# A change to a kernel

A Trainium2 kernel in Tile for eight cores. Each change is traced through the code before it is run; then its result is given, and at the end why.

## The kernel

This version passes the check below.

~~~python
import numpy as np
import ml_dtypes
import concourse.bass as bass
from concourse import mybir
BF = mybir.dt.bfloat16
F32 = mybir.dt.float32
ACT = mybir.ActivationFunctionType
ALU = mybir.AluOpType
AX = mybir.AxisListType
NB = 4
H = 8
EPS_LN = 1e-5
SAFE_HI, SAFE_LO = 1e25, 1e-25
EPS_QK = 128 * 1e-6
class Op:
    def __init__(self, eng, us, need=(), make=None, take=(), give=(), loose=False, small=0.0):
        self.eng, self.us, self.need, self.make, self.take, self.give, self.loose, self.small = eng, us, need, make, take, give, loose, small
class Planner:
    HOP = 0.22
    EASE = 0.02
    MULG = [0, 1, 0, 0, 0, 1, 0, 0]
    SQA = [0, 0, 0, 0, 0, 0, 1, 1]
    SQQ = [0, 0, 0, 0, 1, 1, 0, 1]
    MULG2 = [1, 0, 0, 1, 1, 1, 1, 1]
    CCG = [0, 0, 0, 1, 0, 0, 0, 0]
    OWA = [0, 1, 1, 0, 0, 0, 0, 0, 1, 0, 1, 1, 1, 0, 1, 1]
    HA = [1, 0, 0, 0]
    H2A = [0, 1, 1, 1]
    LATE = [0, 0, 1, 1]
    TICK, PHASE = 3.4133, 1.84
    PRIO = [-16, -7.8, 7.0, 35.6, -14.6, -14.5, -6.6, -2.7, 0.5, -5.4, -25.5, 8.4, -1.2, 3.7, 6.2, -19.5, -7.4, -4.6, -2.5, 12.4, 30.3, -6.5, -9.4, 15.5, -22.6, 4.8, -2.3, 6.2, -9.5, 2.4, 13.3, 2.4, 43.5, -0.6, 6.3, 2.5, 27.6, -16.5, -23.6, 6.8, 6.7, 13.2, -15.5, 1.6, 6.4, 45.5, -102.6, 27.3, 8.5, 12.6, 18.5, -46.6, 3.8, 4.7, 6.2, 11.5, 15.4, 66.3, -8.6, 8.5, 19.4, -56.7, -15.5, 11.6, 22.5, 36.4, 0.8, 8.7, 10.2, 14.5, -1.4, 6.4, 11.5, 1.4, -5.7, 5.5, 24.6, 5.5, 41.4, -22.2, 8.7, -7.8, 31.5, 2.4, 44.3, 5.4, 39.5, 21.4, 55.3, -16.5, 18.6, 2.5, 25.4, 0.8, 24.7, 35.2, 1.5, -8.6, -1.5, 10.4, -30.7, -23.5, 36.6, -10.5, 142.4, 4.8, 3.7, 47.2, 5.5, 0.4, 14.3, -53.1, 3.5, -4.8, 11.5, 11.2]
    CAP = {"bk": 5, "zz": 3, "raw": 5, "sq": 4, "cs": 2, "rot": 6, "rb": 4, "pt": 4, "ow": 2, "hid": 3}
    def __init__(self):
        self.free = {"P": 4.0, "A": 3.0, "V": 5.0, "G": 1.0}
        self.done = {"x0": (4.5, "X"), "x1": (6.5, "X"), "wv": (8.0, "X")}
        self.cols = {}
        self.back = {t: [(0.0, None)] * n for t, n in self.CAP.items()}
    def start(self, op):
        t = self.free[op.eng]
        for k in op.need:
            if k not in self.done:
                return None
            end, eng = self.done[k]
            t = max(t, end + (self.HOP if eng != op.eng else 0.0))
        for tag in set(op.take):
            n = op.take.count(tag)
            if len(self.back[tag]) < n:
                return None
            t = max(t, sorted(self.back[tag])[n - 1][0] + self.HOP)
        return t
    def pe(self, t, op):
        t += op.small
        left = (op.us - op.small) * 1950
        warm = lambda i: self.cols.get(i, 0) >= 3300
        while left > 1e-6:
            i = int((t + self.PHASE) // self.TICK)
            rate = 1200 if not warm(i - 1) else 1950 if warm(i - 2) else 2400
            n = min(left, max(1.0, ((i + 1) * self.TICK - self.PHASE - t) * rate))
            self.cols[i] = self.cols.get(i, 0) + n
            left -= n
            t += n / rate
        return t
    def run(self, threads):
        live = []
        for rank, g in threads:
            op = next(g, None)
            if op is not None:
                live.append([rank, g, op, None])
        while live:
            best = None
            for th in live:
                op = th[2]
                t = self.start(op)
                if t is not None and th[3] is not None and th[3][1] != op.eng:
                    t = max(t, th[3][0] + self.HOP)
                elif t is not None and th[3] is not None:
                    t = max(t, th[3][0])
                if t is not None and (best is None or t + self.EASE * th[0] < best[0]):
                    best = (t + self.EASE * th[0], t, th)
            assert best is not None, [(th[0], th[2].eng, th[2].need, th[2].take) for th in live]
            _, t, th = best
            op = th[2]
            end = self.pe(t, op) if op.eng == "P" else t + op.us
            self.free[op.eng] = end
            for tag in op.take:
                self.back[tag].sort()
                self.back[tag].pop(0)
            for tag in op.give:
                self.back[tag].append((end, None))
            try:
                th[2] = next(th[1])
                th[3] = (end, op.eng) if not th[2].loose else None
            except StopIteration:
                live.remove(th)
            if op.make is not None:
                self.done[op.make] = (end, op.eng)
def input_shard_spec():
    ax = ("core_a", "core_b", "hbm")
    return {"L0_attn_x": (ax, None, None), "L0_c": (ax, None)}
def _consts():
    pos = np.arange(256, dtype=np.float64)[None, :]
    freq = 1250.0 ** (-np.arange(64, dtype=np.float64) / 64)[:, None]
    rad = pos * freq
    cos = np.tile(np.cos(rad), (2, 1))
    sin = np.tile(np.sin(rad), (2, 1))
    ident = np.eye(128)
    i = np.arange(128)
    neg = np.where(i[None, :] < i[:, None], -1e30, 0.0)
    half = np.zeros((128, 2))
    half[:64, 0] = 1
    half[64:, 1] = 1
    ones = np.ones((128, 128))
    big = np.concatenate([cos, sin, ident, neg, ones, half], axis=1)
    sel = np.zeros((128, 4, 128))
    for k in range(4):
        for a in range(2):
            sel[2 * k + a, k, 64 * a : 64 * a + 64] = 1
    both = sel.reshape(128, 512)
    exact = np.zeros((128, 640))
    for h in range(4):
        exact[h, 128 * h : 128 * h + 128] = 1
    exact[:, 512:640] = np.where(i[None, :] > i[:, None], -1e30, 0.0)
    return [a.astype(ml_dtypes.bfloat16) for a in (big, both, exact)]
def kernel(tc, ins, outs):
    nc = tc.nc
    x_d, c_d = ins["L0_attn_x"], ins["L0_c"]
    out_d = outs[0]
    big_np, sel_np, exact_np = _consts()
    big_d = nc.inline_tensor(big_np, name="k_big")
    sel_d = nc.inline_tensor(sel_np, name="k_sel")
    exact_d = nc.inline_tensor(exact_np, name="k_exact")
    CW = big_np.shape[1]
    from contextlib import ExitStack
    with ExitStack() as es:
        cp = es.enter_context(tc.sbuf_pool(name="const", bufs=1))
        wp = es.enter_context(tc.sbuf_pool(name="work", bufs=2))
        pp = es.enter_context(tc.psum_pool(name="ps", bufs=1))
        def ps(name, dt=F32, tag="bk"):
            return pp.tile([128, 512 if dt == F32 else 1024], dt, name=name, tag=tag, bufs=Planner.CAP[tag])
        c_sb = cp.tile([4, 128], BF, name="c_sb")
        nc.sync.dma_start(out=c_sb[:], in_=c_d[:, :])
        big = cp.tile([128, CW], BF, name="big")
        nc.scalar.dma_start(out=big[:], in_=big_d[:, :])
        x_sb = cp.tile([128, 8, 128], BF, name="x_sb")
        xs = x_d[:, :, :].rearrange("b (p t) c -> p b (t c)", t=2)
        nc.sync.dma_start(out=x_sb[:, 0:2, :].rearrange("p (b t) c -> p b (t c)", t=2), in_=xs[:, 0:1])
        wmod = cp.tile([128, 768], BF, name="wmod")
        nc.sync.dma_start(out=wmod[:], in_=ins["L0_wmod"][:, :])
        wraw = cp.tile([128, 2, 1024], BF, name="wraw")
        nc.scalar.dma_start(out=wraw[:, 0, :], in_=ins["L0_attn_wq"][:, :, :].rearrange("m h d -> m (h d)"))
        nc.sync.dma_start(out=wraw[:, 1, :], in_=ins["L0_attn_wk"][:, :, :].rearrange("m h d -> m (h d)"))
        nc.sync.dma_start(out=x_sb[:, 2:8, :].rearrange("p (b t) c -> p b (t c)", t=2), in_=xs[:, 1:4])
        wv = cp.tile([128, 1024], BF, name="wv")
        nc.sync.dma_start(out=wv[:], in_=ins["L0_attn_wv"][:, :, :].rearrange("m h d -> m (h d)"))
        wo = cp.tile([128, 8, 128], BF, name="wo")
        nc.sync.dma_start(out=wo[:], in_=ins["L0_attn_wo"][:, :, :].rearrange("h d m -> d h m"))
        sel8 = cp.tile([128, 512], BF, name="sel8")
        nc.sync.dma_start(out=sel8[:], in_=sel_d[:, :])
        b1r = cp.tile([32, 128], BF, name="b1r")
        nc.sync.dma_start(out=b1r[:], in_=ins["L0_ffn_b1"][:, :].rearrange("e (t p) -> (e t) p", p=128))
        wr = cp.tile([128, 8], BF, name="wr")
        nc.sync.dma_start(out=wr[:], in_=ins["L0_ffn_Wr"][:, :])
        br = cp.tile([1, 8], BF, name="br")
        nc.sync.dma_start(out=br[:], in_=ins["L0_ffn_br"][None, :])
        b2 = cp.tile([8, 128], BF, name="b2")
        nc.sync.dma_start(out=b2[:], in_=ins["L0_ffn_b2"][:, :])
        w1 = cp.tile([128, 8, 512], BF, name="w1")
        w2 = cp.tile([128, 32, 128], BF, name="w2")
        w1_d = ins["L0_ffn_W1"][:, :, :].rearrange("e c f -> c e f")
        w2_d = ins["L0_ffn_W2"][:, :, :].rearrange("e (t p) c -> p (e t) c", p=128)
        for g in range(2):
            nc.sync.dma_start(out=w1[:, 4 * g : 4 * g + 4, :], in_=w1_d[:, 4 * g : 4 * g + 4, :])
            nc.sync.dma_start(out=w2[:, 16 * g : 16 * g + 16, :], in_=w2_d[:, 16 * g : 16 * g + 16, :])
        cos = big[:, 0:256]
        sin = big[:, 256:512]
        ident = big[:, 512:640]
        neg = big[:, 640:768]
        ones = big[:, 768:896]
        half = big[:, 896:898]
        eps_ln = cp.tile([128, 1], F32, name="eps_ln")
        nc.vector.memset(eps_ln[:], EPS_LN)
        eps_qk = cp.tile([128, 1], F32, name="eps_qk")
        nc.vector.memset(eps_qk[:], EPS_QK)
        NS = mybir.DependencyInfo(mybir.DependencyClass.NoSync, mybir.DependencyReason.DATA)
        phase = {"gate": None, "insts": [], "on": True}
        def act_t(*args, **kw):
            i = nc.scalar.activation(*args, **kw)
            if not phase["on"]:
                return i
            phase["insts"].append(i.ins)
            if phase["gate"] is not None:
                tc.add_manual_dep(i.ins, phase["gate"].name, NS, reason="table phase")
            return i
        def table_phase(name):
            g = nc.scalar.preload_act_table_set(name)
            for i in phase["insts"]:
                tc.add_manual_dep(g.ins, i.name, NS, reason="table phase")
            if phase["gate"] is not None:
                tc.add_manual_dep(g.ins, phase["gate"].name, NS, reason="table phase")
            phase["gate"], phase["insts"] = g.ins, []
        table_phase("natural_log_exp_and_others")
        psc = ps("psc", BF)
        nc.tensor.transpose(psc[:, 0:4], c_sb[:], ident[0:4, 0:4])
        th = cp.tile([128, 4], F32, name="th")
        nc.vector.tensor_scalar_max(th[:], psc[:, 0:4], -80.0)
        act_t(th[:], th[:], ACT.Exp, scale=-1.0)
        nc.vector.tensor_scalar_add(th[:], th[:], 1.0)
        nc.vector.reciprocal(th[:], th[:])
        sT = cp.tile([128, 4], BF, name="sT")
        nc.vector.tensor_tensor(sT[:], th[:], psc[:, 0:4], op=ALU.mult)
        psm = ps("psm")
        for j in range(6):
            nc.tensor.matmul(psm[:, 4 * j : 4 * j + 4], lhsT=wmod[:, 128 * j : 128 * j + 128], rhs=sT[:], start=True, stop=True)
        modT = cp.tile([128, 6, 4], F32, name="modT")
        nc.vector.tensor_copy(modT[:].rearrange("p a b -> p (a b)"), psm[:, 0:24])
        for j in (1, 4):
            nc.vector.tensor_scalar_add(modT[:, j, :], modT[:, j, :], 1.0)
        wqk = cp.tile([128, 2, 4, 2, 2, 64], BF, name="wqk")
        for s in range(2):
            src = wraw[:, s, :].rearrange("m (p a e f) -> m e p a f", p=4, a=2, e=2)
            for e in range(2):
                nc.vector.tensor_copy(wqk[:, s, :, e, :, :], src[:, e])
        wvo = cp.tile([128, 1024], BF, name="wvo")
        gate = cp.tile([128, 3, 4, 128], F32, name="gate")
        b1T = cp.tile([128, 32], F32, name="b1T")
        def setup2():
            yield Op("P", 0.5, need=["wv"], take=["bk"])
            psv = ps("psv", BF)
            for h in range(8):
                nc.tensor.transpose(psv[:, 128 * h : 128 * h + 128], wv[:, 128 * h : 128 * h + 128], ident)
            yield Op("V", 1.07, give=["bk"])
            wvT = cp.tile([128, 8, 128], BF, name="wvT")
            nc.vector.tensor_copy(wvT[:].rearrange("p h m -> p (h m)"), psv[:])
            for q in range(2):
                yield Op("P", 0.26, take=["bk"])
                psw = ps("psw")
                for i in range(4):
                    nc.tensor.matmul(psw[:, 128 * i : 128 * i + 128], lhsT=wvT[:, 4 * q + i, :], rhs=wo[:, 4 * q + i, :], start=True, stop=True)
                yield Op("A", 0.48, give=["bk"], make=("wvo", q))
                nc.scalar.copy(wvo[:, 512 * q : 512 * q + 512], psw[:])
        def setup3():
            yield Op("V", 0.7)
            g = cp.tile([128, 3, 4], F32, name="g_c")
            gn = cp.tile([128, 2, 4], F32, name="g_n")
            gm = cp.tile([128, 2, 4], F32, name="g_m")
            src = modT[:, 2:6:3, :]
            nc.vector.tensor_scalar_max(g[:, 0:2], src, 0.25)
            nc.vector.tensor_scalar_min(gn[:], src, -0.25)
            nc.vector.tensor_scalar(gm[:], src, 0.0, None, op0=ALU.is_ge)
            nc.vector.tensor_tensor(g[:, 0:2], g[:, 0:2], gn[:], op=ALU.subtract)
            nc.vector.tensor_tensor(g[:, 0:2], g[:, 0:2], gm[:], op=ALU.mult)
            nc.vector.tensor_tensor(g[:, 0:2], g[:, 0:2], gn[:], op=ALU.add)
            nc.vector.reciprocal(g[:, 2, :], g[:, 1, :])
            ghi = cp.tile([128, 3, 4], BF, name="g_hi")
            nc.vector.tensor_copy(ghi[:], g[:])
            glo = cp.tile([128, 3, 4], BF, name="g_lo")
            nc.vector.tensor_tensor(glo[:], g[:], ghi[:], op=ALU.subtract)
            for j in range(3):
                yield Op("P", 0.55, take=["bk"])
                psg = ps("psg")
                for b in range(4):
                    for n, part in enumerate((ghi, glo)):
                        nc.tensor.matmul(psg[:, b * 128 : b * 128 + 128], lhsT=part[:, j, b : b + 1].to_broadcast([128, 128]), rhs=ident, start=(n == 0), stop=(n == 1))
                yield Op("A", 0.48, give=["bk"], make=("gate", j))
                nc.scalar.copy(gate[:, j].rearrange("p b c -> p (b c)"), psg[:])
            yield Op("P", 0.1, take=["zz"])
            psb = ps("psb", BF, tag="zz")
            nc.tensor.transpose(psb[:, 0:32], b1r[:], ident[0:32, 0:32])
            yield Op("V", 0.1, give=["zz"], make="b1T")
            nc.vector.tensor_copy(b1T[:], psb[:, 0:32])
        def norm(src, b, name, newton=False):
            yield Op("V", 0.75)
            st = wp.tile([128, 2, 6], F32, name=name + "_st")
            ag = wp.tile([128, 2, 2], F32, name=name + "_ag")
            for t in range(2):
                nc.vector.bn_stats(st[:, t, :], src(t))
                nc.vector.bn_aggr(ag[:, t, :], st[:, t, :])
            ln = wp.tile([128, 2], F32, name=name + "_ln")
            rs = wp.tile([128, 2], F32, name=name + "_rs")
            if newton:
                yield from rsqrt_dve(rs[:], ag[:, :, 1], 2, EPS_LN)
            else:
                yield Op("A", 0.45)
                act_t(ln[:], ag[:, :, 1], ACT.Ln, bias=eps_ln[:])
                act_t(rs[:], ln[:], ACT.Exp, scale=-0.5)
            return ag, rs
        def norm_T(src, ag, rs, b, jscale, jbias, dst, name, make, act):
            yield Op("V", 0.48)
            xn = wp.tile([128, 2, 128], BF, name=name)
            for t in range(2):
                nc.vector.tensor_scalar(xn[:, t, :], src(t), ag[:, t, 0:1], rs[:, t : t + 1], op0=ALU.subtract, op1=ALU.mult)
            yield Op("P", 0.13, take=["zz"])
            pst = ps("psT", BF, tag="zz")
            for t in range(2):
                nc.tensor.transpose(pst[:, 128 * t : 128 * t + 128], xn[:, t, :], ident)
            yield Op("A" if act else "V", 0.3 if act else 0.38, give=["zz"], make=make)
            pst_t = pst[:, 0:256].rearrange("c (t p) -> c t p", t=2)
            if act:
                nc.scalar.activation(dst, pst_t, ACT.Identity, scale=modT[:, jscale, b : b + 1], bias=modT[:, jbias, b : b + 1])
            else:
                nc.vector.tensor_scalar(dst, pst_t, modT[:, jscale, b : b + 1], modT[:, jbias, b : b + 1], op0=ALU.mult, op1=ALU.add)
        def rsqrt_dve(dst, src, n, eps):
            I32 = mybir.dt.int32
            yield Op("V", 0.55)
            xe = wp.tile([128, n], F32, name="nw_x", tag="nw_x%d" % n)
            nc.vector.tensor_scalar_add(xe[:], src, eps)
            hb = wp.tile([128, n], I32, name="nw_h", tag="nw_h%d" % n)
            nc.vector.tensor_scalar(hb[:], xe[:].bitcast(I32), 1, None, op0=ALU.logical_shift_right)
            y = wp.tile([128, n], F32, name="nw_y", tag="nw_y%d" % n)
            nc.vector.tensor_scalar(y[:].bitcast(I32), hb[:], -1.0, float(0x5F3759DF), op0=ALU.mult, op1=ALU.add)
            t = wp.tile([128, n], F32, name="nw_t", tag="nw_t%d" % n)
            for k in range(2):
                yield Op("V", 0.6)
                nc.vector.tensor_tensor(t[:], y[:], y[:], op=ALU.mult)
                nc.vector.scalar_tensor_tensor(t[:], xe[:], -0.5, t[:], op0=ALU.mult, op1=ALU.mult)
                nc.vector.scalar_tensor_tensor(dst if k == 1 else y[:], t[:], 1.5, y[:], op0=ALU.add, op1=ALU.mult)
        x1 = cp.tile([128, 8, 128], F32, name="x1")
        x1r = cp.tile([128, 8, 128], F32, name="x1r")
        h2T = cp.tile([128, 4, 256], BF, name="h2T")
        wgt = cp.tile([128, 8, 8], F32, name="wgt")
        wgtT = cp.tile([8, 8, 128], BF, name="wgtT")
        S = {}
        rTs = [cp.tile([128, 256], BF, name="rT%d" % i) for i in range(2)]
        rls = cp.tile([128, 64], F32, name="rls")
        pt1s = [cp.tile([128, 2, 2, 256], BF, name="pt1_%d" % i) for i in range(4)]
        for rT_ in rTs:
            nc.gpsimd.memset(rT_[:], 0.0)
        for pt1 in pt1s:
            nc.gpsimd.memset(pt1[:, :, :, 0:128], 0.0)
        def stage_h(b):
            src = lambda t: x_sb[:, 2 * b + t, :]
            yield Op("V", 0.0, need=["x%d" % min(b, 1)] + ([("y", 1)] if b == 3 else []))
            ag, rs = yield from norm(src, b, "ln1")
            hT = wp.tile([128, 256], BF, name="hT", bufs=4)
            qk = wp.tile([128, 4, 2, 2, 256], BF, name="qk", bufs=3)
            v = wp.tile([128, 2, 8, 128], BF, name="v", bufs=3)
            S[b] = dict(hT=hT, qk=qk, v=v)
            yield from norm_T(src, ag, rs, b, 1, 0, hT[:].rearrange("c (p t) -> c t p", t=2), "xa", ("hT", b), Planner.HA[b])
        def t_proj(u, pl):
            b, hf = U[u]
            p = 2 * hf + pl
            R = S.setdefault((u, pl), {})
            pqs = []
            for s in range(2):
                yield Op("P", 0.26, need=[("hT", b)], take=["bk"])
                pq = ps("pq")
                pqs.append(pq)
                for e in range(2):
                    nc.tensor.matmul(pq[:, e * 256 : e * 256 + 256], lhsT=wqk[:, s, p, e].rearrange("m a f -> m (a f)"), rhs=S[b]["hT"][:], start=True, stop=True)
            for s in range(2):
                yield Op("A", 0.48, take=["raw"] if s == 0 else [], give=["bk"], make=("raw", u, pl, s))
                if s == 0:
                    R["raw"] = wp.tile([128, 2, 2, 256], BF, name="raw", bufs=5)
                nc.scalar.copy(R["raw"][:, s].rearrange("p e t -> p (e t)"), pqs[s][:])
        def t_sq(u, pl):
            R = S.setdefault((u, pl), {})
            act = Planner.SQQ[u]
            yield Op("A" if act else "G", 0.52 if act else 1.11, need=[("raw", u, pl, 0)], take=["sq"], make=("sq", u, pl, 0))
            raw = R["raw"]
            R["sq"] = sq = wp.tile([128, 2, 2, 256], BF, name="sq", bufs=4)
            if act:
                nc.scalar.activation(sq[:, 0].rearrange("p e t -> p (e t)"), raw[:, 0].rearrange("p e t -> p (e t)"), ACT.Square)
            else:
                nc.gpsimd.tensor_tensor(sq[:, 0], raw[:, 0], raw[:, 0], op=ALU.mult)
            act = Planner.SQA[u]
            yield Op("A" if act else "G", 0.52 if act else 1.11, need=[("raw", u, pl, 1)], make=("sq", u, pl, 1))
            if act:
                nc.scalar.activation(sq[:, 1].rearrange("p e t -> p (e t)"), raw[:, 1].rearrange("p e t -> p (e t)"), ACT.Square)
            else:
                nc.gpsimd.tensor_tensor(sq[:, 1], raw[:, 1], raw[:, 1], op=ALU.mult)
        def t_rope(u, pl):
            R = S.setdefault((u, pl), {})
            pool = pl == 1 and Planner.CCG[u]
            yield Op("G" if pool else "V", 2.07 if pool else 0.6, need=[("raw", u, pl, 0), ("raw", u, pl, 1)], take=["cs"], make=("cc", u, pl))
            rv = R["raw"][:].rearrange("p s e t -> p (s e) t")
            cc = wp.tile([128, 4, 256], BF, name="cc")
            ss = wp.tile([128, 4, 256], BF, name="ss")
            (nc.gpsimd if pool else nc.vector).tensor_tensor(cc[:], rv, cos.unsqueeze(1).to_broadcast([128, 4, 256]), op=ALU.mult)
            yield Op("V", 0.6, loose=True)
            nc.vector.tensor_tensor(ss[:], rv, sin.unsqueeze(1).to_broadcast([128, 4, 256]), op=ALU.mult)
            yield Op("V", 0.79, need=[("cc", u, pl)], take=["rot"], give=["cs", "raw"], make=("rot", u, pl))
            R["rot"] = rot = wp.tile([128, 2, 2, 256], BF, name="rot", bufs=6)
            c4 = cc[:].rearrange("p (s e) t -> p s e t", s=2)
            s4 = ss[:].rearrange("p (s e) t -> p s e t", s=2)
            nc.vector.tensor_tensor(rot[:, :, 0, :], c4[:, :, 0, :], s4[:, :, 1, :], op=ALU.subtract)
            nc.vector.tensor_tensor(rot[:, :, 1, :], c4[:, :, 1, :], s4[:, :, 0, :], op=ALU.add)
        def t_r(u):
            b, hf = U[u]
            for pl in range(2):
                yield Op("P", 0.18, small=0.18, need=[("sq", u, pl, 0), ("sq", u, pl, 1)], take=["zz"] if pl == 0 else [], give=["sq"])
                if pl == 0:
                    ssq = ps("ssq", tag="zz")
                sq = S[(u, pl)]["sq"]
                for t in range(2):
                    for s in range(2):
                        col = ((t * 2 + s) * 2 + pl) * 2
                        for e in range(2):
                            nc.tensor.matmul(ssq[:, col : col + 2], lhsT=sq[:, s, e, 128 * t : 128 * t + 128], rhs=half, start=(e == 0), stop=(e == 1))
            yield Op("A", 0.43, give=["zz"])
            r = wp.tile([128, 2, 8], BF, name="r")
            lnr = wp.tile([128, 16], F32, name="lnr")
            act_t(lnr[:], ssq[:, 0:16], ACT.Ln, bias=eps_qk[:])
            act_t(r[:].rearrange("p t k -> p (t k)"), lnr[:], ACT.Exp, scale=-0.5)
            yield Op("P", 0.13, take=["zz"])
            prt = ps("prt", BF, tag="zz")
            for t in range(2):
                nc.tensor.transpose(prt[0:8, 128 * t : 128 * t + 128], r[:, t], ident)
            yield Op("V", 0.2, need=[("prb", u - 2)] if u >= 2 else [], give=["zz"])
            rT = rTs[hf]
            nc.vector.tensor_copy(rT[0:8, :], prt[0:8, 0:256])
            rbs = []
            prbs = []
            for pl in range(2):
                yield Op("P", 0.26, take=["bk"], make=("prb", u) if pl == 1 else None)
                prb = ps("prb")
                prbs.append(prb)
                for s in range(2):
                    k = s * 2 + pl
                    nc.tensor.matmul(prb[:, 256 * s : 256 * s + 256], lhsT=sel8[:, 128 * k : 128 * k + 128], rhs=rT[:], start=True, stop=True)
            for pl in range(2):
                yield Op("A", 0.48, take=["rb"], give=["bk"], make=("rb", u, pl))
                rb = wp.tile([128, 2, 256], BF, name="rb", bufs=4)
                S[(u, pl)]["rb"] = rb
                nc.scalar.copy(rb[:].rearrange("p s t -> p (s t)"), prbs[pl][:])
        def t_mul(u, pl):
            b, hf = U[u]
            pool = (Planner.MULG2 if pl else Planner.MULG)[u]
            yield Op("G" if pool else "V", 2.07 if pool else 0.6, need=[("rb", u, pl), ("rot", u, pl)], give=["rb", "rot"], make=("qk", u, pl))
            eng = nc.gpsimd if pool else nc.vector
            R = S[(u, pl)]
            eng.tensor_tensor(S[b]["qk"][:, 2 * hf + pl], R["rot"][:], R["rb"][:].unsqueeze(2).to_broadcast([128, 2, 2, 256]), op=ALU.mult)
        def t_v(u):
            b, hf = U[u]
            for t in range(2):
                yield Op("P", 0.26, need=[("hT", b), ("wvo", hf)], take=["bk"], loose=True)
                pv = ps("pv")
                nc.tensor.matmul(pv[:], lhsT=S[b]["hT"][:, 128 * t : 128 * t + 128], rhs=wvo[:, 512 * hf : 512 * hf + 512], start=True, stop=True)
                yield Op("A", 0.48, give=["bk"], make=("v", u, t))
                nc.scalar.copy(S[b]["v"][:, t, 4 * hf : 4 * hf + 4].rearrange("p h m -> p (h m)"), pv[:])
        def qs(b, h, e, lo, hi):
            a = 64 * (h % 2)
            return S[b]["qk"][a : a + 64, h // 2, 0, e, lo:hi]
        def ks(b, h, e, lo, hi):
            a = 64 * (h % 2)
            return S[b]["qk"][a : a + 64, h // 2, 1, e, lo:hi]
        def add_max(us, exact, lo):
            sel4, mT = exact
            w = 256 - lo
            for i in range(2):
                for a in range(2):
                    h = 2 * i + a
                    nc.tensor.matmul(us[a][:, w * i : w * i + w], lhsT=sel4[:, 128 * h : 128 * h + 128], rhs=mT[:, lo:256], start=False, stop=False, skip_group_check=True)
        def stage_m(b, hf, ex):
            mask = ex[:, 512:640]
            mx = wp.tile([128, 2, 2, 2], BF, name="mx")
            for t in range(2):
                us = [ps("um") for a in range(2)]
                w = 128 * (t + 1)
                for a in range(2):
                    nc.tensor.matmul(
                        us[a][:, 0 : 2 * w].rearrange("p (k j) -> p k j", k=2)[:, :, w - 128 : w], lhsT=ident, rhs=mask.unsqueeze(1).to_broadcast([128, 2, 128]), start=True, stop=False, skip_group_check=True
                    )
                for e in range(2):
                    for i in range(2):
                        for a in range(2):
                            h = 4 * hf + 2 * i + a
                            nc.tensor.matmul(us[a][:, w * i : w * i + w], lhsT=qs(b, h, e, 128 * t, 128 * t + 128), rhs=ks(b, h, e, 0, w), start=False, stop=(e == 1), skip_group_check=True)
                for a in range(2):
                    nc.vector.tensor_reduce(mx[:, t, :, a], us[a][:, 0 : 2 * w].rearrange("p (k j) -> p k j", k=2), axis=AX.X, op=ALU.max, negate=True)
            pm = ps("pm", BF, tag="zz")
            for t in range(2):
                nc.tensor.transpose(pm[0:4, 128 * t : 128 * t + 128], mx[:, t].rearrange("p k a -> p (k a)"), ident)
            mT = wp.tile([4, 256], BF, name="mT")
            nc.vector.tensor_copy(mT[:], pm[0:4, 0:256])
            return ex[0:4, 0:512], mT
        def t_check():
            yield Op("V", 0.7, need=[("ow", 7, 0), ("ow", 7, 1)])
            hi = wp.tile([128, 1], F32, name="ck_hi")
            lo = wp.tile([128, 1], F32, name="ck_lo")
            nc.vector.tensor_reduce(hi[:], rls[:], axis=AX.X, op=ALU.max)
            nc.vector.tensor_reduce(lo[:], rls[:], axis=AX.X, op=ALU.min)
            nc.vector.tensor_scalar(hi[:], hi[:], SAFE_HI, None, op0=ALU.is_le)
            nc.vector.tensor_scalar(lo[:], lo[:], SAFE_LO, None, op0=ALU.is_ge)
            ok = wp.tile([128, 1], BF, name="ck_ok")
            nc.vector.tensor_tensor(ok[:], hi[:], lo[:], op=ALU.mult)
            yield Op("P", 0.03, small=0.03, take=["zz"])
            pc = ps("pc", tag="zz")
            nc.tensor.matmul(pc[:, 0:1], lhsT=ones, rhs=ok[:], start=True, stop=True)
            yield Op("V", 0.1, give=["zz"])
            cnt = wp.tile([128, 2], BF, name="ck_cnt")
            nc.vector.tensor_copy(cnt[:], pc[:, 0:1].to_broadcast([128, 2]))
            yield Op("G", 6.0)
            with tc.collective(replica_groups=[list(range(8))], shared_outs=[flags[:]], sems=1) as cc:
                inc = cc.remote_dma_broadcast_einops(flags[:], cnt[:], remote_sem=cc.sems[0], repeat="R p f -> S p R f")
                cc.wait_inc(cc.sems[0], inc, acquire=[flags[:]])
            yield Op("V", 0.3)
            least = wp.tile([128, 1], F32, name="ck_least")
            nc.vector.tensor_reduce(least[:], flags[:, :, 0], axis=AX.X, op=ALU.min)
            nc.vector.tensor_scalar(bad[:], least[:], 127.5, None, op0=ALU.is_lt)
        def t_x(u, ex=None):
            b, hf = U[u]
            pt1 = pt1s[u % 4]
            need = [("qk", u, 0), ("qk", u, 1)] + ([("y", u - 4)] if u >= 4 else [])
            if ex is not None:
                yield Op("P", 2.0, need=need, take=["bk", "bk"])
                exact = stage_m(b, hf, ex)
                yield Op("V", 0.1, give=["bk", "bk"])
            for blk in range(2):
                lo, n = 128 * blk, 256 - 128 * blk
                yield Op("P", 0.85 - 0.3 * blk, need=need, take=["bk", "bk"], loose=True)
                us = [ps("w%d" % blk) for a in range(2)]
                for a in range(2):
                    dst = us[a][:, 0 : 2 * n].rearrange("p (k j) -> p k j", k=2)[:, :, 0:128]
                    nc.tensor.matmul(dst, lhsT=ident, rhs=neg.unsqueeze(1).to_broadcast([128, 2, 128]), start=True, stop=False, skip_group_check=True)
                if ex is not None:
                    add_max(us, exact, lo)
                for e in range(2):
                    for i in range(2):
                        for a in range(2):
                            h = 4 * hf + 2 * i + a
                            nc.tensor.matmul(us[a][:, n * i : n * i + n], lhsT=ks(b, h, e, lo, lo + 128), rhs=qs(b, h, e, lo, 256), start=False, stop=(e == 1), skip_group_check=True)
                for a in range(2):
                    yield Op("A", 0.48 - 0.21 * blk, take=["pt"] if blk + a == 0 else [], give=["bk"], make=("x", u) if blk + a == 2 else None)
                    if blk + a == 0:
                        pt0 = wp.tile([128, 2, 2, 256], BF, name="pt0", bufs=4)
                        S[b][("pt", hf)] = (pt0, pt1)
                    dst = pt0[:, :, a, :] if blk == 0 else pt1[:, :, a, 128:256]
                    act_t(dst, us[a][:, 0 : 2 * n].rearrange("p (k j) -> p k j", k=2), ACT.Exp)
        def t_y(u):
            b, hf = U[u]
            pls = []
            for t in range(2):
                yield Op("P", 0.72, small=0.19, need=[("x", u), ("v", u, 0), ("v", u, 1)] + ([("ow", u - 1, 0)] if hf else []), take=["bk", "bk"] + (["ow"] if t + hf == 0 else []), give=["pt"] if t == 1 else [], make=("y", u) if t == 1 else None, loose=True)
                v = S[b]["v"]
                pt0, pt1 = S[b][("pt", hf)]
                if t + hf == 0:
                    S[b]["ow"] = [wp.tile([128, 8, 128], BF, name="ow", bufs=4) for _ in range(2)]
                js = [(pt0[:, :, :, t:256:2], 0), (pt1[:, :, :, t:256:2], 1)]
                pl = ps("pl")
                po = ps("po")
                pls.append((pl, po))
                for i in range(4):
                    for n, (pt, jt) in enumerate(js):
                        nc.tensor.matmul(pl[:, i : i + 1], lhsT=pt[:, i // 2, i % 2, :], rhs=ones[:, 0:1], start=(n == 0), stop=(n == len(js) - 1))
                for i in range(4):
                    for n, (pt, jt) in enumerate(js):
                        nc.tensor.matmul(po[:, 128 * i : 128 * i + 128], lhsT=pt[:, i // 2, i % 2, :], rhs=v[:, jt, 4 * hf + i, :], start=(n == 0), stop=(n == len(js) - 1))
                act = Planner.OWA[2 * u + t]
                yield Op("V", 0.09 if act else 0.72, give=["bk"] if act else ["bk", "bk"], make=None if act else ("ow", u, t))
                rl = rls[:, 16 * b + 8 * hf + 4 * t : 16 * b + 8 * hf + 4 * t + 4]
                nc.vector.reciprocal(rl, pl[:, 0:4])
                if act:
                    yield Op("A", 1.04, give=["bk"], make=("ow", u, t))
                    for i in range(4):
                        nc.scalar.activation(S[b]["ow"][t][:, 4 * hf + i], po[:, 128 * i : 128 * i + 128], ACT.Copy, scale=rl[:, i : i + 1])
                    continue
                nc.vector.tensor_tensor(
                    S[b]["ow"][t][:, 4 * hf : 4 * hf + 4], po[:].rearrange("p (h m) -> p h m", h=4), rl.unsqueeze(2).to_broadcast([128, 4, 128]), op=ALU.mult
                )
        def t_fin(b, late=False):
            yield Op("P", 1.05, need=[("ow", 2 * b, 0), ("ow", 2 * b, 1), ("ow", 2 * b + 1, 0), ("ow", 2 * b + 1, 1)], take=["bk"], give=["ow"])
            ows = S[b]["ow"]
            pa = ps("pa")
            for t in range(2):
                for h in range(8):
                    nc.tensor.matmul(pa[:, 128 * t : 128 * t + 128], lhsT=ident, rhs=ows[t][:, h, :], start=(h == 0), stop=(h == 7))
            yield Op("V", 0.34, need=[("gate", 0)], give=["bk"])
            tmp = wp.tile([128, 2, 128], F32, name="atmp")
            nc.vector.tensor_tensor(tmp[:], pa[:, 0:256].rearrange("p (t c) -> p t c", t=2), gate[:, 0, b, :].unsqueeze(1).to_broadcast([128, 2, 128]), op=ALU.mult)
            yield Op("V", 0.45, make=("x1", b))
            nc.vector.tensor_tensor(x1[:, 2 * b : 2 * b + 2, :], tmp[:], x_sb[:, 2 * b : 2 * b + 2, :], op=ALU.add)
            src = lambda t: x1[:, 2 * b + t, :]
            ag, rs = yield from norm(src, b, "ln2", late)
            yield from norm_T(src, ag, rs, b, 4, 3, h2T[:, b, :].rearrange("c (t p) -> c t p", t=2), "xz", ("h2T", b), Planner.H2A[b])
            yield Op("P", 0.28, take=["zz"])
            plg = ps("plg", tag="zz")
            for t in range(2):
                nc.tensor.matmul(plg[:, 8 * t : 8 * t + 8], lhsT=h2T[:, b, 128 * t : 128 * t + 128], rhs=wr[:], start=True, stop=False)
                nc.tensor.matmul(plg[:, 8 * t : 8 * t + 8], lhsT=ones[0:1, :], rhs=br[:], start=False, stop=True)
            yield Op("V", 0.08, give=["zz"])
            lg = wp.tile([128, 2, 8], F32, name="lg", bufs=4)
            nc.vector.tensor_copy(lg[:].rearrange("p t e -> p (t e)"), plg[:, 0:16])
            yield from t_z(b, lg, late)
        def t_x1r(b):
            yield Op("G", 0.68, need=[("x1", b), ("gate", 2)], make=("x1r", b))
            nc.gpsimd.tensor_tensor(x1r[:, 2 * b : 2 * b + 2, :], x1[:, 2 * b : 2 * b + 2, :], gate[:, 2, b, :].unsqueeze(1).to_broadcast([128, 2, 128]), op=ALU.mult)
        def t_z(b, lg, tanh=False):
            def expo(t):
                f = t[:].rearrange("p t e -> p (t e)")
                yield Op("A", 0.11)
                if not tanh:
                    act_t(f, f, ACT.Exp)
                    return
                act_t(f, f, ACT.Tanh, scale=0.5)
                yield Op("V", 0.65)
                den = wp.tile([128, 16], F32, name="den")
                nc.vector.tensor_scalar(den[:], f, -1.0, 1.0, op0=ALU.mult, op1=ALU.add)
                nc.vector.reciprocal(den[:], den[:])
                nc.vector.scalar_tensor_tensor(f, f, 1.0, den[:], op0=ALU.add, op1=ALU.mult)
            yield Op("V", 0.5)
            top = wp.tile([128, 2, 8], F32, name="top")
            for t in range(2):
                nc.vector.max(top[:, t, :], lg[:, t, :])
            bc = lambda a: a.to_broadcast([128, 2, 8])
            ex = wp.tile([128, 2, 8], F32, name="ex")
            nc.vector.tensor_tensor(ex[:], lg[:], bc(top[:, :, 0:1]), op=ALU.subtract)
            mk = wp.tile([128, 2, 8], F32, name="mk")
            nc.vector.tensor_tensor(mk[:], lg[:], bc(top[:, :, 1:2]), op=ALU.is_ge)
            yield from expo(ex)
            yield Op("V", 0.6)
            sm = wp.tile([128, 2, 1], F32, name="sm")
            nc.vector.tensor_reduce(sm[:].rearrange("p t o -> p (t o)"), ex[:], axis=AX.X, op=ALU.add)
            nc.vector.reciprocal(sm[:], sm[:])
            ex2 = wp.tile([128, 2, 8], F32, name="ex2")
            nc.vector.scalar_tensor_tensor(ex2[:], ex[:], -1.0, bc(sm[:]), op0=ALU.add, op1=ALU.mult)
            yield from expo(ex2)
            yield Op("V", 1.0, make=("wgt", b))
            nc.vector.tensor_tensor(ex2[:], ex2[:], mk[:], op=ALU.mult)
            sm2 = wp.tile([128, 2, 1], F32, name="sm2")
            nc.vector.tensor_reduce(sm2[:].rearrange("p t o -> p (t o)"), ex2[:], axis=AX.X, op=ALU.add)
            nc.vector.reciprocal(sm2[:], sm2[:])
            wslc = wgt[:, 2 * b : 2 * b + 2, :]
            nc.vector.tensor_tensor(wslc, ex2[:], bc(sm2[:]), op=ALU.mult)
            wb = wp.tile([128, 2, 8], BF, name="wb")
            nc.vector.tensor_copy(wb[:], wslc)
            yield Op("P", 0.13, take=["zz"])
            pw = ps("pw", BF, tag="zz")
            for t in range(2):
                nc.tensor.transpose(pw[0:8, 128 * t : 128 * t + 128], wb[:, t, :], ident)
            yield Op("V", 0.2, give=["zz"], make=("wgtT", b))
            nc.vector.tensor_copy(wgtT[:, 2 * b : 2 * b + 2, :].rearrange("p t k -> p (t k)"), pw[0:8, 0:256])
        def t_hid(g):
            rhs = h2T[:, 2 * g : 2 * g + 2, :].rearrange("p b t -> p (b t)")
            phs = []
            def gelu():
                e, f, b, ph = phs.pop(0)
                n = 512 if b is None else 256
                yield Op("A", 0.57 if b is None else 0.3, need=[("ph", g, e, f, b)], loose=True, take=["hid"] if f == 0 and not b else [], give=["bk"], make=("hid", g, e, b) if f == 3 else None)
                if f == 0 and not b:
                    S[("hid", g, e)] = wp.tile([128, 4, 512], BF, name="hid", bufs=3)
                lo = 256 * (b or 0)
                act_t(S[("hid", g, e)][:, f, lo : lo + n], ph[:, 0:n], ACT.Gelu, bias=b1T[:, 4 * e + f : 4 * e + f + 1])
            for e, b in [(e, None) for e in range(7)] + [(7, 0), (7, 1)]:
                for f in range(4):
                    cols = rhs if b is None else rhs[:, 256 * b : 256 * b + 256]
                    n = 512 if b is None else 256
                    yield Op("P", 0.26 if b is None else 0.13, need=["gelu", "b1T", ("h2T", 2 * g), ("h2T", 2 * g + 1)], take=["bk"], make=("ph", g, e, f, b), loose=True)
                    ph = ps("ph")
                    nc.tensor.matmul(ph[:, 0:n], lhsT=w1[:, e, 128 * f : 128 * f + 128], rhs=cols, start=True, stop=True)
                    phs.append((e, f, b, ph))
                    if len(phs) > 1:
                        yield from gelu()
            yield from gelu()
        def t_out(g):
            b0 = 2 * g
            yield Op("P", 0.26, need=[("wgtT", b0), ("wgtT", b0 + 1)] + (["b2w"] if g else ["gelu"]), take=["bk"])
            pb = ps("pb")
            for k in range(4):
                nc.tensor.matmul(pb[:, 128 * k : 128 * k + 128], lhsT=wgtT[:, 4 * g + k, :], rhs=b2[:], start=True, stop=True)
            yield Op("V", 0.6, need=[("x1r", b0), ("x1r", b0 + 1)], give=["bk"])
            acc = wp.tile([128, 4, 128], F32, name="acc")
            nc.vector.tensor_tensor(acc[:], pb[:].rearrange("p (k c) -> p k c", k=4), x1r[:, 4 * g : 4 * g + 4, :], op=ALU.add)
            obs = []
            for e in range(8):
                for b in range(2):
                    yield Op("P", 0.53, need=[("hid", g, e, b if e == 7 else None)], take=["bk"], give=["hid"] if b == 1 else [], make="b2w" if (g, e, b) == (0, 6, 1) else None, loose=True)
                    py = ps("py")
                    hid = S[("hid", g, e)]
                    for t in range(2 * b, 2 * b + 2):
                        for f in range(4):
                            nc.tensor.matmul(py[:, 128 * t : 128 * t + 128], lhsT=hid[:, f, 128 * t : 128 * t + 128], rhs=w2[:, 4 * e + f, :], start=(f == 0), stop=(f == 3))
                    yield Op("V", 0.53, give=["bk"])
                    for k in range(2 * b, 2 * b + 2):
                        nc.vector.scalar_tensor_tensor(acc[:, k, :], py[:, 128 * k : 128 * k + 128], wgt[:, 4 * g + k, e : e + 1], acc[:, k, :], op0=ALU.mult, op1=ALU.add)
                    if e == 7:
                        yield Op("V", 0.34, need=[("gate", 1)], make=("ob", g, b))
                        ob = wp.tile([128, 2, 128], BF, name="ob")
                        nc.vector.tensor_tensor(ob[:], acc[:, 2 * b : 2 * b + 2, :], gate[:, 1, b0 + b, :].unsqueeze(1).to_broadcast([128, 2, 128]), op=ALU.mult)
                        obs.append(ob)
            yield Op("G", 0.1)
            send(b0, obs)
        flags = cp.tile([128, 8, 2], BF, name="flags")
        bad = cp.tile([128, 1], mybir.dt.int32, name="bad")
        every = cp.tile([128, 4, 8, 256], BF, name="every")
        def send(b0, obs):
            dst = every[:, b0 : b0 + 2]
            od = out_d[:, :, :].rearrange("(r b) (p t) c -> b p r (t c)", r=8, t=2)
            with tc.collective(replica_groups=[list(range(8))], shared_outs=[dst], sems=2) as cc:
                incs = [
                    cc.remote_dma_broadcast_einops(every[:, b0 + i], obs[i][:].rearrange("p t c -> p (t c)"), remote_sem=cc.sems[i], repeat="R p f -> S p R f")
                    for i in range(2)
                ]
                for i in range(2):
                    cc.wait_inc(cc.sems[i], incs[i], acquire=[every[:, b0 + i]])
                    nc.sync.dma_start(out=od[b0 + i], in_=every[:, b0 + i])
        U = [(b, hf) for b in range(4) for hf in range(2)]
        def t_gelu():
            yield Op("A", 1.3, need=[("x", 7)] + [("wgt", b) for b in range(4) if not Planner.LATE[b]], make="gelu")
            if phase["on"]:
                table_phase("gelu_and_others")
        def all_threads(ex=None):
            th = [stage_h(0), setup2(), setup3(), t_check()]
            for u in range(8):
                for pl in range(2):
                    th += [t_proj(u, pl), t_sq(u, pl), t_rope(u, pl), t_mul(u, pl)]
                th += [t_r(u), t_v(u), t_x(u, ex), t_y(u)]
                if u % 2:
                    th += [t_fin(u // 2, late=Planner.LATE[u // 2] and ex is None), t_x1r(u // 2)]
                elif u < 6:
                    th += [stage_h(u // 2 + 1)]
            th += [t_gelu(), t_hid(0), t_out(0), t_hid(1), t_out(1)]
            return [p for n, p in enumerate(zip(Planner.PRIO, th)) if ex is None or n not in (1, 2, 3)]
        E = mybir.EngineType
        with tc.manual_schedule(engines={E.PE, E.Activation, E.DVE, E.Pool}):
            Planner().run(all_threads())
        unsafe = nc.values_load(bad[0:1, 0:1], min_val=0, max_val=1, skip_runtime_bounds_check_because="a comparison gives 0 or 1")
        with tc.If(unsafe > 0, preferred_fallthrough_block=False):
            phase["on"] = False
            ex = wp.tile([128, 640], BF, name="ex_c")
            nc.sync.dma_start(out=ex[:], in_=exact_d[:, :])
            again = Planner()
            for k in [("wvo", 0), ("wvo", 1), ("gate", 0), ("gate", 1), ("gate", 2), "b1T"]:
                again.done[k] = (0.0, "A")
            again.run(all_threads(ex))
~~~

## The check

Each version is built for the chip and then run in the instruction-level simulator with its race detector on. The run must end, and the outputs must be finite and agree with the reference within bounds. A version can fail by a data race, a semaphore race, a deadlock, NaN or inf, wrong values, a read of memory that it has not written, or a refusal by the build. The simulator fills memory that was never written with NaN and refuses most reads of bytes that still belong to an earlier tile. Tile gives a tile its slot at its first write; tiles of one tag take their slots in the order in which the code first writes them, while other ready work may be reordered; a deadlock over slots is found when the kernel is built.

## Change 1, to the kernel above

~~~diff
--- before.py
+++ after.py
@@ -18,17 +18,18 @@
 class Planner:
     HOP = 0.22
     EASE = 0.02
-    MULG = [0, 1, 0, 0, 0, 1, 0, 0]
-    SQA = [0, 0, 0, 0, 0, 0, 1, 1]
-    SQQ = [0, 0, 0, 0, 1, 1, 0, 1]
-    MULG2 = [1, 0, 0, 1, 1, 1, 1, 1]
-    CCG = [0, 0, 0, 1, 0, 0, 0, 0]
-    OWA = [0, 1, 1, 0, 0, 0, 0, 0, 1, 0, 1, 1, 1, 0, 1, 1]
-    HA = [1, 0, 0, 0]
-    H2A = [0, 1, 1, 1]
+    MULG = [1, 0, 0, 1, 1, 0, 1, 1]
+    SQA = [0, 0, 0, 0, 1, 0, 0, 0]
+    SQQ = [0, 0, 0, 0, 0, 0, 0, 0]
+    MULG2 = [0, 0, 0, 0, 0, 0, 0, 0]
+    CCG = [0, 0, 0, 0, 0, 0, 0, 0]
+    OWA = [0, 0, 0, 0, 0, 0, 0, 0, 0, 0, 0, 0, 0, 0, 0, 0]
+    HA = [0, 0, 0, 0]
+    H2A = [0, 0, 0, 0]
+    MSK = [0, 0, 0, 0, 0, 0, 0, 0]
     LATE = [0, 0, 1, 1]
     TICK, PHASE = 3.4133, 1.84
-    PRIO = [-16, -7.8, 7.0, 35.6, -14.6, -14.5, -6.6, -2.7, 0.5, -5.4, -25.5, 8.4, -1.2, 3.7, 6.2, -19.5, -7.4, -4.6, -2.5, 12.4, 30.3, -6.5, -9.4, 15.5, -22.6, 4.8, -2.3, 6.2, -9.5, 2.4, 13.3, 2.4, 43.5, -0.6, 6.3, 2.5, 27.6, -16.5, -23.6, 6.8, 6.7, 13.2, -15.5, 1.6, 6.4, 45.5, -102.6, 27.3, 8.5, 12.6, 18.5, -46.6, 3.8, 4.7, 6.2, 11.5, 15.4, 66.3, -8.6, 8.5, 19.4, -56.7, -15.5, 11.6, 22.5, 36.4, 0.8, 8.7, 10.2, 14.5, -1.4, 6.4, 11.5, 1.4, -5.7, 5.5, 24.6, 5.5, 41.4, -22.2, 8.7, -7.8, 31.5, 2.4, 44.3, 5.4, 39.5, 21.4, 55.3, -16.5, 18.6, 2.5, 25.4, 0.8, 24.7, 35.2, 1.5, -8.6, -1.5, 10.4, -30.7, -23.5, 36.6, -10.5, 142.4, 4.8, 3.7, 47.2, 5.5, 0.4, 14.3, -53.1, 3.5, -4.8, 11.5, 11.2]
+    PRIO = [-1, 0.3, 27.3, 5.0, 1.2, 14.6, -1.2, 0.5, -10.7, 15.7, 4.8999999999999995, -5.4, -1.3, 1.9, 1.7, -2.9, -5.0, 2.2, 15.6, -0.2, 1.5, 2.3000000000000003, 15.7, 11.9, 1.6, -0.30000000000000004, 2.9, 2.7, -1.9, 2.4, -2.0, 3.2, 16.6, 10.8, 3.5, 3.3000000000000003, 16.700000000000003, 6.8999999999999995, 2.6, 0.7, -8.1, 3.7, -6.9, -3.0, 3.2, 17.6, 7.8, 3.5, 4.3, 17.700000000000003, 7.8999999999999995, 3.6, 1.7, 4.9, 4.7, 0.10000000000000009, 4.4, -3.0, 5.2, 30.6, 8.8, -10.5, 5.3, 18.700000000000003, 7.9, 4.6, 2.7, 5.9, 5.7, 1.1, -1.0, 6.2, 19.6, 9.8, 5.5, 6.3, 22.7, 3.9, -0.4, 3.7, 12.9, 6.7, 2.1, 6.4, -1.0, 7.2, 20.6, 10.8, 6.5, 7.3, 20.700000000000003, 10.9, 6.6, 4.7, 7.9, 7.7, 3.1, 8.2, 21.6, 11.8, -17.5, -3.7, 21.700000000000003, 7.9, 7.6, 5.7, 8.9, 20.7, 4.1, 5.4, -24.0, -12.6, 10.4, 4.5, 12.4, 12.5]
     CAP = {"bk": 5, "zz": 3, "raw": 5, "sq": 4, "cs": 2, "rot": 6, "rb": 4, "pt": 4, "ow": 2, "hid": 3}
     def __init__(self):
         self.free = {"P": 4.0, "A": 3.0, "V": 5.0, "G": 1.0}
@@ -146,7 +147,7 @@
         nc.sync.dma_start(out=x_sb[:, 0:2, :].rearrange("p (b t) c -> p b (t c)", t=2), in_=xs[:, 0:1])
         wmod = cp.tile([128, 768], BF, name="wmod")
         nc.sync.dma_start(out=wmod[:], in_=ins["L0_wmod"][:, :])
-        wraw = cp.tile([128, 2, 1024], BF, name="wraw")
+        wraw = wp.tile([128, 2, 1024], BF, name="wraw", tag="hid", bufs=3)
         nc.scalar.dma_start(out=wraw[:, 0, :], in_=ins["L0_attn_wq"][:, :, :].rearrange("m h d -> m (h d)"))
         nc.sync.dma_start(out=wraw[:, 1, :], in_=ins["L0_attn_wk"][:, :, :].rearrange("m h d -> m (h d)"))
         nc.sync.dma_start(out=x_sb[:, 2:8, :].rearrange("p (b t) c -> p b (t c)", t=2), in_=xs[:, 1:4])
@@ -350,7 +351,7 @@
             for s in range(2):
                 yield Op("A", 0.48, take=["raw"] if s == 0 else [], give=["bk"], make=("raw", u, pl, s))
                 if s == 0:
-                    R["raw"] = wp.tile([128, 2, 2, 256], BF, name="raw", bufs=5)
+                    R["raw"] = wp.tile([128, 2, 2, 256], BF, name="raw", bufs=6)
                 nc.scalar.copy(R["raw"][:, s].rearrange("p e t -> p (e t)"), pqs[s][:])
         def t_sq(u, pl):
             R = S.setdefault((u, pl), {})
@@ -500,32 +501,44 @@
         def t_x(u, ex=None):
             b, hf = U[u]
             pt1 = pt1s[u % 4]
-            need = [("qk", u, 0), ("qk", u, 1)] + ([("y", u - 4)] if u >= 4 else [])
+            need = [("qk", u, 0), ("qk", u, 1)] + ([("y", u - 4)] if u >= 4 else []) + ([("x", u - 1)] if u and ex is not None else [])
             if ex is not None:
                 yield Op("P", 2.0, need=need, take=["bk", "bk"])
                 exact = stage_m(b, hf, ex)
                 yield Op("V", 0.1, give=["bk", "bk"])
+            clear = Planner.MSK[u] and ex is None
+            def cut(blk):
+                p = pt0[:, :, :, 0:128] if blk == 0 else pt1[:, :, :, 128:256]
+                nc.gpsimd.affine_select(out=p, in_=p, pattern=[[0, 2], [0, 2], [1, 128]], compare_op=ALU.is_ge, fill=0.0, base=0, channel_multiplier=-1)
             for blk in range(2):
                 lo, n = 128 * blk, 256 - 128 * blk
-                yield Op("P", 0.85 - 0.3 * blk, need=need, take=["bk", "bk"], loose=True)
+                yield Op("P", 0.85 - 0.3 * blk - (0.26 if clear else 0.0), need=need, take=["bk", "bk"], make=("w", u, blk), loose=True)
                 us = [ps("w%d" % blk) for a in range(2)]
-                for a in range(2):
-                    dst = us[a][:, 0 : 2 * n].rearrange("p (k j) -> p k j", k=2)[:, :, 0:128]
-                    nc.tensor.matmul(dst, lhsT=ident, rhs=neg.unsqueeze(1).to_broadcast([128, 2, 128]), start=True, stop=False, skip_group_check=True)
+                if not clear:
+                    for a in range(2):
+                        dst = us[a][:, 0 : 2 * n].rearrange("p (k j) -> p k j", k=2)[:, :, 0:128]
+                        nc.tensor.matmul(dst, lhsT=ident, rhs=neg.unsqueeze(1).to_broadcast([128, 2, 128]), start=True, stop=False, skip_group_check=True)
                 if ex is not None:
                     add_max(us, exact, lo)
                 for e in range(2):
                     for i in range(2):
                         for a in range(2):
                             h = 4 * hf + 2 * i + a
-                            nc.tensor.matmul(us[a][:, n * i : n * i + n], lhsT=ks(b, h, e, lo, lo + 128), rhs=qs(b, h, e, lo, 256), start=False, stop=(e == 1), skip_group_check=True)
+                            nc.tensor.matmul(us[a][:, n * i : n * i + n], lhsT=ks(b, h, e, lo, lo + 128), rhs=qs(b, h, e, lo, 256), start=bool(clear and e + i == 0), stop=(e == 1), skip_group_check=True)
+                if clear and blk == 1:
+                    yield Op("G", 0.55, need=[("e0", u)], loose=True)
+                    cut(0)
                 for a in range(2):
-                    yield Op("A", 0.48 - 0.21 * blk, take=["pt"] if blk + a == 0 else [], give=["bk"], make=("x", u) if blk + a == 2 else None)
+                    key = (("e0", u) if blk == 0 else None if clear else ("x", u)) if a == 1 else None
+                    yield Op("A", 0.48 - 0.21 * blk, need=[("w", u, blk)], loose=True, take=["pt"] if blk + a == 0 else [], give=["bk"], make=key)
                     if blk + a == 0:
                         pt0 = wp.tile([128, 2, 2, 256], BF, name="pt0", bufs=4)
                         S[b][("pt", hf)] = (pt0, pt1)
                     dst = pt0[:, :, a, :] if blk == 0 else pt1[:, :, a, 128:256]
                     act_t(dst, us[a][:, 0 : 2 * n].rearrange("p (k j) -> p k j", k=2), ACT.Exp)
+            if clear:
+                yield Op("G", 0.55, make=("x", u))
+                cut(1)
         def t_y(u):
             b, hf = U[u]
             pls = []
@@ -716,7 +729,7 @@
         unsafe = nc.values_load(bad[0:1, 0:1], min_val=0, max_val=1, skip_runtime_bounds_check_because="a comparison gives 0 or 1")
         with tc.If(unsafe > 0, preferred_fallthrough_block=False):
             phase["on"] = False
-            ex = wp.tile([128, 640], BF, name="ex_c")
+            ex = wp.tile([128, 640], BF, name="ex_c", bufs=1)
             nc.sync.dma_start(out=ex[:], in_=exact_d[:, :])
             again = Planner()
             for k in [("wvo", 0), ("wvo", 1), ("gate", 0), ("gate", 1), ("gate", 2), "b1T"]:
~~~

### Trace

1. The diff, hunk by hunk.
 - Planner tables: `MULG`, `SQA`, `SQQ`, `MULG2`, `CCG`, `OWA`, `HA`, `H2A` get new bits; `MSK`, eight zeros, is added.
 - `PRIO`: a new list of weights, consumed by `zip(Planner.PRIO, th)`.
 - `wraw`: from pool `const` to pool `work`, tag "hid", 3 slots.
 - `raw`: 5 slots become 6; `CAP["raw"]` stays 5.
 - `t_x`: a need on `("x", u - 1)` in the exact path, keys `("w", u, blk)` and `("e0", u)`, `loose=True` on the exps, and a `clear` branch with `affine_select`.
 - `ex_c`: `bufs=1`.

2. `PRIO` length. `zip` truncates silently, so a short list would drop threads.
 - Threads: 4 first ones; 8 units × (8 + 4) = 96; two more for each odd unit, 8; `stage_h` for u = 0, 2, 4, 3; five last ones. The sum is 116.
 - The new list, counted in tens, gives eleven full tens ending at `5.4`, then `-24.0, -12.6, 10.4, 4.5, 12.4, 12.5`. That is 116, and no thread is lost.
 - Bit tables: `OWA` has 16 entries and is indexed by `2 * u + t` ≤ 15. The six tables indexed by u have 8, and `HA` and `H2A` have 4.

3. Which engine paths the new bits select.
 - `SQQ` all zero: `nc.gpsimd.tensor_tensor(sq[:, 0], raw[:, 0], raw[:, 0])` runs for every u. All three operands are in SBUF, so the Trainium skill's rule that GpSimd cannot reach PSUM is kept.
 - `SQA[4]` = 1 takes the existing `ACT.Square` branch from SBUF.
 - `MULG` on Pool works on `rot`, `rb` and `qk`, all SBUF.
 - `OWA` all zero: one DVE `tensor_tensor` reads `po` from PSUM and `rl` from SBUF, so there is one PSUM tensor input. The V op gives both `bk` back, matching the tiles `pl` and `po`.
 - `HA`/`H2A` zero: `nc.vector.tensor_scalar(dst, pst_t, modT..., modT...)`; two F32 pointer scalars share a dtype, as the engine requires. `dst` is bf16 in SBUF, so the 4-byte rule for PSUM writes does not apply. These operands are legal.

4. `wraw` in tag "hid". Sizes: 2 × 1024 × 2 = 4096 bytes per partition; `hid` is 4 × 512 × 2 = 4096. Equal.
 - Writers: two DMAs, from the scalar and sync queues, into disjoint halves. Readers: the four `nc.vector.tensor_copy(wqk[:, s, :, e, :, :], src[:, e])`.
 - Could a `hid` tile land on bytes still being read? The first `hid` write is a Gelu inside `t_hid(0)`, traced after all four copies. `wraw` has no later reader: `t_proj` uses `wqk`, also in the exact path. Its release therefore depends only on instructions earlier in the text.
 - Trips: `wraw` takes one slot, hid 0 and hid 1 the next two, hid 2 reuses the first, needing only the copies. From then on `CAP["hid"]` = 3 holds live tiles to three. The planner starts with three free `hid`, correctly, as `wraw` is dead by then. No cycle over this tag arises.

5. Space. `const` loses 4096 bytes; `raw` gains one slot of 2 × 2 × 256 × 2 = 2048; `ex_c` loses one of 1280. With the shared tag the total shrinks by 3328 bytes. The later `hid` call passes `name="hid"` and no `tag=`; other tiles here are likewise shared by name, so the tag is the same.

6. `raw` at 6 slots. `t_rope` gives "raw" back, while `t_sq` also reads it. Can a new `raw` write wait on a square that is traced later? With five planned live and six real slots, one late square leaves a free slot. The change eases this place.

7. `t_x` with `MSK` zero. `clear = 0 and ...` is 0 for every u in both paths.
 - Hence `if not clear` issues the `neg` matmuls with `start=True`, and `bool(0)` gives `start=False` to the score matmuls, as before. `cut` is never called, and no `affine_select` is issued.
 - The zero region is a whole bank per quadrant: u = 0, blk 0 has n = 256, each `us[a]` 512 fp32 columns, exactly one bank. The `neg` matmul clears the bits, writes columns 0:128 of both halves and sets those; the score matmuls add there and overwrite the rest on e = 0, then add on e = 1. Blk 1: n = 128, all 256 columns are masked first. Unchanged arithmetic.
 - In the exact path, `add_max` writes after the mask and before the scores, as before.

8. The planner keys of `t_x`. A thread's ops are always taken in order, so `loose=True` alters estimated times only.
 - u = 0: P makes `("w",0,0)`; exp a=0 takes `pt`; exp a=1 makes `("e0",0)`; P makes `("w",0,1)`; the last exp makes `("x",0)`. The `e0` key has no consumer, harmlessly. `("x", u)` still comes with the last of four exps, before `t_y` reads `pt0` and `pt1`. Last unit: `("x",7)` is also what `t_gelu` needs.
 - Each P takes two `bk` and each exp gives one, so the accounts match.
 - `pt1s[u % 4]` for u = 4 is still held by `("y", 0)`.

9. The exact path's new need. u = 0: `if u and ...` adds none. u = 5 waits for `("x",4)`, u = 7 for `("x",6)`. Can that stop the planner? x(u−1) needs qk and y(u−5), none of which needs x(u). With x in order, x(0) to x(3) hold four `pt`, then y(0) frees one and y(1) needs only `("ow",0,0)`. The chain advances. It also limits live `mT` tiles (two slots) to one unit.
 - `pm` uses "zz" without a take, with three slots. Whether three others could be live there depends on the plan, which cannot be fully run by hand; no changed line adds such a holder.

10. Order under the new weights. `rls` is never cleared, and `t_check` needs only unit 7's `ow`. Could another unit's `reciprocal(rl, ...)` be traced after the check? The `t_y` weights are -2.9, -1.9, -6.9, 0.1, 1.1, 2.1, 3.1, 4.1, nearly rising, and the `t_x` weights rise from 1.7 to 8.9. Multiplied by `EASE` 0.02 they shift starts by under 0.2 µs. `t_check` has 5.0, behind all of them. Also `t_y(7)` needs `("ow",6,0)`. A late earlier unit looks improbable.
 - `v` with three slots: `stage_h(3)` needs `("y",1)`, which itself needs `("ow",0,0)`. The second half of y(0), which is ready long before, should be traced by then.
 - Table phase: `t_gelu` still waits for x(7) and `wgt` 0 and 1; units 2 and 3 use the Newton and Tanh routes, unchanged.

11. `ex_c` with one slot: one tile, one DMA, written once inside the `If`; every reader follows it. One slot suffices.

12. Weighing. No changed line yields an unordered access, an illegal operand or a read before a write. What remains is a slot cycle or a planner assertion from the new order, possible but unsupported by the lines. The riskiest new access is a Gelu writing over `wraw`'s bytes, closed by the `wqk` copies that all precede it, with the wait Tile adds for the slot. The forecast is a pass.

Verdict before the run: it passes the check (chance of passing: 83 in 100).

### Result

The version passed the check.

## Why change 1 passed

A near version deadlocked:

~~~text
concourse.bass_interp.DeadlockException: Deadlock detected!
Tile w0_3618 (needed by I-3620, InstMatmult from kernel.py::514) is waiting for a slot of tag 'bk' of pool 'ps' (bufs=5); all of that tag's slots are held by w0_3577, w0_3578, w0_3617, w1_3596, w1_3597.
Tile mT_3575 (needed by I-3576, InstTensorCopy from kernel.py::474) is waiting for a slot of tag 'mT' (without tag= or offset=, a tile's tag is its name) of pool 'work' (bufs=2); all of that tag's slots are held by mT_3488, mT_3537.
If the tiles on a line above must be live at the same time, raise bufs= for their tag or give some of them another tag.
[cut]
~~~

From that version to this one (the hunks that bear on the fault; 5 others are left out):

~~~diff
--- before.py
+++ after.py
@@ -19,15 +19,16 @@
     HOP = 0.22
     EASE = 0.02
-    MULG = [1, 1, 0, 0, 0, 1, 0, 1]
-    SQA = [0, 0, 0, 0, 0, 0, 1, 0]
-    SQQ = [0, 0, 0, 0, 1, 1, 0, 0]
-    MULG2 = [0, 0, 0, 1, 1, 0, 1, 1]
-    CCG = [0, 0, 0, 1, 1, 0, 0, 1]
-    OWA = [0, 1, 0, 0, 0, 0, 0, 0, 1, 1, 1, 0, 0, 1, 0, 1]
+    MULG = [1, 0, 0, 1, 1, 0, 1, 1]
+    SQA = [0, 0, 0, 0, 1, 0, 0, 0]
+    SQQ = [0, 0, 0, 0, 0, 0, 0, 0]
+    MULG2 = [0, 0, 0, 0, 0, 0, 0, 0]
+    CCG = [0, 0, 0, 0, 0, 0, 0, 0]
+    OWA = [0, 0, 0, 0, 0, 0, 0, 0, 0, 0, 0, 0, 0, 0, 0, 0]
     HA = [0, 0, 0, 0]
-    H2A = [1, 0, 0, 1]
+    H2A = [0, 0, 0, 0]
+    MSK = [0, 0, 0, 0, 0, 0, 0, 0]
     LATE = [0, 0, 1, 1]
     TICK, PHASE = 3.4133, 1.84
-    PRIO = [-28, -32.8, 43.0, 243.6, -42.6, -864.5, -92.6, -190.7, -43.5, -345.4, 6.5, -146.6, -70.2, -43.3, -4.8, 41.5, -20.4, -16.6, -42.5, 15.4, -3.7, -33.5, -218.4, 8.5, 25.4, 6.8, -11.3, 25.2, 3.5, 33.4, -279.7, -22.6, -236.5, -478.6, 54.3, -12.5, -212.4, 48.5, -537.6, -8.2, -63.3, 14.2, 32.5, -7.4, -44.6, -32.5, -101.6, 50.3, 35.5, -34.4, 61.5, -221.6, 31.8, -34.3, 29.2, -4.5, 8.4, -351.7, 9.4, 12.5, 65.4, 93.3, -9.5, -42.4, 31.5, -194.6, 27.8, -12.3, -8.8, 20.5, 54.6, -21.6, 77.5, -358.6, -0.7, 45.5, -218.4, 57.5, -244.6, 19.8, 12.7, 27.2, 16.5, 38.4, -92.7, 30.4, 9.5, -33.6, 15.3, -432.5, -81.4, 37.5, -242.6, 16.8, 28.7, -42.8, 31.5, 15.4, 43.5, -33.6, 156.3, -77.5, 58.6, 50.5, 229.4, -7.2, 39.7, -661.8, 20.5, 36.4, 280.3, -230.1, 38.5, 36.2, 39.5, 41.2]
+    PRIO = [-1, 0.3, 27.3, 5.0, 1.2, 14.6, -1.2, 0.5, -10.7, 15.7, 4.8999999999999995, -5.4, -1.3, 1.9, 1.7, -2.9, -5.0, 2.2, 15.6, -0.2, 1.5, 2.3000000000000003, 15.7, 11.9, 1.6, -0.30000000000000004, 2.9, 2.7, -1.9, 2.4, -2.0, 3.2, 16.6, 10.8, 3.5, 3.3000000000000003, 16.700000000000003, 6.8999999999999995, 2.6, 0.7, -8.1, 3.7, -6.9, -3.0, 3.2, 17.6, 7.8, 3.5, 4.3, 17.700000000000003, 7.8999999999999995, 3.6, 1.7, 4.9, 4.7, 0.10000000000000009, 4.4, -3.0, 5.2, 30.6, 8.8, -10.5, 5.3, 18.700000000000003, 7.9, 4.6, 2.7, 5.9, 5.7, 1.1, -1.0, 6.2, 19.6, 9.8, 5.5, 6.3, 22.7, 3.9, -0.4, 3.7, 12.9, 6.7, 2.1, 6.4, -1.0, 7.2, 20.6, 10.8, 6.5, 7.3, 20.700000000000003, 10.9, 6.6, 4.7, 7.9, 7.7, 3.1, 8.2, 21.6, 11.8, -17.5, -3.7, 21.700000000000003, 7.9, 7.6, 5.7, 8.9, 20.7, 4.1, 5.4, -24.0, -12.6, 10.4, 4.5, 12.4, 12.5]
     CAP = {"bk": 5, "zz": 3, "raw": 5, "sq": 4, "cs": 2, "rot": 6, "rb": 4, "pt": 4, "ow": 2, "hid": 3}
     def __init__(self):
@@ -501,16 +502,21 @@
             b, hf = U[u]
             pt1 = pt1s[u % 4]
-            need = [("qk", u, 0), ("qk", u, 1)] + ([("y", u - 4)] if u >= 4 else [])
+            need = [("qk", u, 0), ("qk", u, 1)] + ([("y", u - 4)] if u >= 4 else []) + ([("x", u - 1)] if u and ex is not None else [])
             if ex is not None:
                 yield Op("P", 2.0, need=need, take=["bk", "bk"])
                 exact = stage_m(b, hf, ex)
                 yield Op("V", 0.1, give=["bk", "bk"])
+            clear = Planner.MSK[u] and ex is None
+            def cut(blk):
+                p = pt0[:, :, :, 0:128] if blk == 0 else pt1[:, :, :, 128:256]
+                nc.gpsimd.affine_select(out=p, in_=p, pattern=[[0, 2], [0, 2], [1, 128]], compare_op=ALU.is_ge, fill=0.0, base=0, channel_multiplier=-1)
             for blk in range(2):
                 lo, n = 128 * blk, 256 - 128 * blk
-                yield Op("P", 0.85 - 0.3 * blk, need=need, take=["bk", "bk"], loose=True)
+                yield Op("P", 0.85 - 0.3 * blk - (0.26 if clear else 0.0), need=need, take=["bk", "bk"], make=("w", u, blk), loose=True)
                 us = [ps("w%d" % blk) for a in range(2)]
-                for a in range(2):
-                    dst = us[a][:, 0 : 2 * n].rearrange("p (k j) -> p k j", k=2)[:, :, 0:128]
-                    nc.tensor.matmul(dst, lhsT=ident, rhs=neg.unsqueeze(1).to_broadcast([128, 2, 128]), start=True, stop=False, skip_group_check=True)
+                if not clear:
+                    for a in range(2):
+                        dst = us[a][:, 0 : 2 * n].rearrange("p (k j) -> p k j", k=2)[:, :, 0:128]
+                        nc.tensor.matmul(dst, lhsT=ident, rhs=neg.unsqueeze(1).to_broadcast([128, 2, 128]), start=True, stop=False, skip_group_check=True)
                 if ex is not None:
                     add_max(us, exact, lo)
~~~

The easiest place to break is the exact path's two-slot tag `mT`. `stage_m` writes `mT`, and its last reader is the blk 1 `add_max`. If a third unit's `stage_m` is traced before the blk 1 `add_max` of both of two earlier units, its `mT` must wait for a slot.

The added `([("x", u - 1)] if u and ex is not None else [])` prevents this. `("x", u - 1)` is made only at the last exp of unit u-1, after both its `add_max` calls, so one unit's `mT` readers are all traced before the next `stage_m`.

The near version has no such need, and its message shows the result: `mT_3575` waits while `mT_3488` and `mT_3537` hold both slots. Likely `w0_3577` and `w0_3578` belong to the unit of `mT_3575`. Their `add_max` cannot run, so they keep two `bk` slots, while `w0_3618`, likely of an earlier unit that holds an `mT`, waits for `bk`. That closes a cycle. The cut message does not name which unit owns each tile.

The rule is in the code and message: two `mT` slots, five `bk`. The kernel before change 1 also lacks the need; it passed, so its plan order closed no such cycle. Whether the new `PRIO` alone would have sufficed: not run. The near version gave no program, so nothing reached a chip.

The trace in hindsight. The forecast was right. Step 9 decided it, seeing that the need limits live `mT`, but step 12 named the `wraw` slot as the riskiest access instead.

False:
- Step 8, "alters estimated times only": `run` picks the next thread by those times, so the order across threads changes too.
- Step 9, "y(1) needs only ("ow",0,0)": also `("x", 1)` and both `("v", 1, t)`.
- Step 10, "rise from 1.7 to 8.9": the last `t_x` weight is 20.7 (8.9 is `t_v(7)`); so "under 0.2 µs" should be 0.414, and "behind all of them" fails for `t_x` 5.7, 6.7, 7.7 and 20.7.
- Step 10, "units 2 and 3 use the Newton and Tanh routes": `LATE` is indexed by `u // 2`, so these are batches 2 and 3, units 4 to 7, and only outside the exact path.

Steps 6, 9 (on `pm`) and 10 rested on a plan not run by hand. The pass settles those doubts for this order.

To carry over. When planner weights change, check each tag the planner does not account for (here `mT`) for how many interleaved units can hold it, and look for a need that makes one unit's last reader precede the next unit's write.
